# A change to a kernel

A Trainium2 kernel in raw Bass. Each change is traced through the code before it is run; then its result is given, and at the end why.

## The inputs

From the reference program:

~~~python
kernel_name = 'mk_gnn_resnorm_d4_gnn_r64_8779f1'
~~~

The reference program's inputs, by name, type and shape:

~~~text
x: float32 [50000, 256]
src: int32 [25000]
dst: int32 [25000]
edge_attr_3: float32 [25000, 3]
L0_gnn_W1: float32 [512, 512]
L0_gnn_b1: float32 [512]
L0_gnn_W2: float32 [512, 256]
L0_gnn_b2: float32 [256]
L1_gnn_W: float32 [256, 256]
L1_gnn_a_src: float32 [8, 32]
L1_gnn_a_dst: float32 [8, 32]
L1_gnn_edge_W: float32 [256, 3]
L1_gnn_edge_b: float32 [256]
L1_gnn_bias: float32 [256]
L2_gnn_Wv: float32 [256, 256]
L2_gnn_bv: float32 [256]
L2_gnn_wq: float32 [256]
L2_gnn_bq: float32 []
L2_gnn_wk: float32 [256]
L2_gnn_bk: float32 []
L3_gnn_W_conv: float32 [256, 128]
L3_gnn_b_conv: float32 [128]
L3_gnn_W_lin: float32 [128, 256]
L3_gnn_b_lin: float32 [256]
~~~

## The kernel

This version passes the check below. Parts that the changes do not touch are left out, as marked.

~~~python
from collections import namedtuple
from contextlib import ExitStack
import concourse.bass as bass
from concourse import mybir
F32 = mybir.dt.float32
F32R = mybir.dt.float32r
BF16 = mybir.dt.bfloat16
I32 = mybir.dt.int32
ALU = mybir.AluOpType
ACT = mybir.ActivationFunctionType
AX = mybir.AxisListType
P = 128
NODES = 50000
EDGES = 25000
FEAT = 256
HIDDEN = 512
# ... lines 17 to 21 left out
HC = HIDDEN // P
UNROLL = 4
TILES = -(-EDGES // (P * UNROLL)) * UNROLL
# ... lines 25 to 27 left out
MAP_COLS = -(-NODES // P)
PLAIN_COLS = NODES // P
TAIL = NODES - PLAIN_COLS * P
BATCH = 15
PIECE = 5
NOWHERE = 1 << 20
LOW = -1.0e30
EPS = 1e-5
Tile = namedtuple("Tile", "t slot pair turn")
ScanSpace = namedtuple("ScanSpace", "total between carry")
class Memory:
    pass
def tile_at(g, u, lag, unroll=UNROLL, tiles=TILES):
    t = g * unroll + (u - lag)
# ... lines 42 to 50 stand in the diff
        with eng.Fori(peeled, bodies) as g:
            for u in range(unroll):
                step(g, u)
    for u in range(lag):
        step(bodies + u // unroll, u % unroll)
def wait(eng, sem, value):
    if not (isinstance(value, int) and value <= 0):
        eng.wait_ge(sem, value)
def hold(eng, sem, value):
    if not (isinstance(value, int) and value <= 0):
        eng.wait_ge(sem, value)
        eng.nop(nofuse=True)
def col(ap, t, n=1):
    return ap[:, t:t + n] if isinstance(t, int) else ap[:, bass.ds(t, n)]
def tile_rows(ap, t):
    return ap[t * P:(t + 1) * P, :] if isinstance(t, int) else ap[bass.ds(t * P, P), :]
class Chain:
    def __init__(self, eng, sem, base=0):
        self.eng, self.sem, self.base, self.n = eng, sem, base, 0
    def __call__(self, ins):
        self.n += 1
        ins.then_inc(self.sem, 1)
        self.eng.wait_ge(self.sem, self.base + self.n)
# ... lines 74 to 86 left out
def build(nc, d, out):
    ctx = ExitStack()
    with ctx:
        def sb(name, shape, dt=F32):
            return ctx.enter_context(nc.sbuf_tensor(name, shape, dt))
        def dram(name, shape, dt=F32):
            return nc.dram_tensor(name, shape, dt).ap()
        bank = [ctx.enter_context(nc.psum_tensor(f"bank{i}", [P, 512], F32)) for i in range(8)]
# ... lines 95 to 139 left out
def weights(nc, d, m, sb):
    m.w1, m.w2 = sb("w1", [P, 2, 2 * FC, HIDDEN], F32R), sb("w2", [P, 2, HC, FEAT], F32R)
# ... lines 142 to 149 left out
    rows = ("b2", "bias", "bv", "bl", "q_row", "k_row")
    m.b2, m.bias, m.bv, m.res_bias, m.q_row, m.k_row = (sb(n + "_all", [P, FEAT]) for n in rows)
# ... lines 152 to 155 left out
    with (ctx, nc.Block() as block):
# ... lines 157 to 160 left out
        w1, w2 = tmp("w1", [P, 2 * FC, HIDDEN]), tmp("w2", [P, HC, FEAT])
# ... lines 162 to 166 left out
        stats = tmp("bias_stats", [P, 6])
# ... lines 168 to 171 left out
        loads = [
# ... lines 173 to 176 left out
            (m.bias[:], d.L1_bias.partition_broadcast(P)),
# ... lines 178 to 184 left out
        def _(sp):
            with nc.allow_non_contiguous_dma("columns of small vectors"):
                for to, frm in loads:
                    sp.dma_start(to, frm).then_inc(s.load_done, 16)
            sp.wait_ge(s.parts_done, 1)
            sp.dma_start(m.b1_parts[:], b1_split[:].rearrange("o k n -> o (k n)")).then_inc(s.parts_in, 16)
            for to, parts in ((m.res_parts, res_split), (m.bias_parts, bias_split), (m.bv_parts, bv_split)):
                sp.dma_start(to[:], parts[:].rearrange("o k n -> o (k n)")).then_inc(s.parts_in, 16)
# ... lines 193 to 220 left out
        def _(dve):
            link = Chain(dve, s.dve_chain)
            def split(row, parts, n):
                link(dve.tensor_copy(parts[:, 0, :], row))
                link(dve.tensor_tensor(rest[:, 0:n], row, parts[:, 0, :], ALU.subtract))
                link(dve.tensor_copy(parts[:, 1, :], rest[:, 0:n]))
                link(dve.tensor_tensor(rest[:, 0:n], rest[:, 0:n], parts[:, 1, :], ALU.subtract))
                return dve.tensor_copy(parts[:, 2, :], rest[:, 0:n])
            dve.wait_ge(s.load_done, 16 * len(loads))
            link(dve.tensor_tensor(w1[:, 0:FC, :], w1[:, 0:FC, :], w1[:, FC:2 * FC, :], ALU.subtract))
            dve.tensor_copy(m.w1[:, 0], w1[:])
            link(dve.tensor_copy(m.w2[:, 0], w2[:]))
            dve.tensor_tensor(m.w1[:, 1], w1[:], m.w1[:, 0].bitcast(F32), ALU.subtract)
            dve.tensor_tensor(m.w2[:, 1], w2[:], m.w2[:, 0].bitcast(F32), ALU.subtract)
# ... lines 235 to 243 left out
            link(dve.bn_stats(stats[:], m.bias[:]))
            dve.nop(nofuse=True)
            link(dve.bn_aggr(m.bias_mv[:], stats[:]))
            dve.tensor_scalar(m.bias_var_eps[:], m.bias_mv[:, 1:2], EPS, None, ALU.add)
            link(split(b1_row[:], b1_split, HIDDEN))
            link(split(m.bias[0:1, :], bias_split, FEAT))
# ... lines 250 to 309 left out
def structure(nc, d, m, outer):
# ... lines 311 to 314 left out
    with ctx:
        def sb(name, shape, dt=F32):
            return ctx.enter_context(nc.sbuf_tensor(name, shape, dt))
# ... lines 318 to 330 left out
        with nc.Block() as block:
            @block.sync
            def _(sp):
                for to, frm, off in flat:
                    sp.dma_start(to[:], frm[off:off + EPAD].rearrange("(b r e) -> r b e", b=BLOCKS, e=P))\
# ... lines 336 to 354 left out
            def _(dve):
# ... lines 356 to 358 left out
                for to, frm in ((dst, dst_i), (prev, prev_i), (nxt, next_i), (src, src_i), (eid, id_i)):
                    ins = dve.tensor_copy(to[:], frm[:])
# ... lines 361 to 400 left out
            def _(pe):
# ... lines 402 to 405 left out
                        ins = pe.transpose(m.bank[2 + k // 2][0:HEADS, at:at + ROWS], opens[:, b, k, :],
                                           m.ident[0:ROWS, 0:ROWS])
                ins.then_inc(s.opens_ready, 1)
                scan_rows_pe(pe, m, s, w, 1, 0, False)
                scan_rows_pe(pe, m, s, w, 1, 1, True)
                pe.wait_ge(s.cols_ready, 1)
                for k, rows in enumerate(cols):
                    for b in range(BLOCKS):
                        at = (k % 2) * TILES + b * ROWS
                        ins = pe.transpose(m.bank[4 + k // 2][:, at:at + ROWS], rows[:, b, :],
                                           m.ident[0:ROWS, 0:ROWS])
                ins.then_inc(s.cols_done, 1)
def load_key(sp, m, s, key, k):
    hold(sp, s.sel_done, k.t - (UNROLL - 1))
# ... lines 420 to 448 stand in the diff
             "zero_done", "map_staged"] + NORM_SEMS
    rings = ["src_in", "dst_in", "key_in", "src_out", "state_out", "map_out"]
    ctx, s = phase(nc, "edge_mlp", names, rings)
    with ctx:
        def sb(name, shape, dt=F32):
            return ctx.enter_context(nc.sbuf_tensor("mlp_" + name, shape, dt))
        idx = sb("idx", [P, UNROLL, 2], I32)
        map_at, map_val = sb("map_at", [P, UNROLL], I32), sb("map_val", [P, UNROLL], I32)
        xs, xd = sb("xs", [P, UNROLL, FEAT]), sb("xd", [P, UNROLL, FEAT])
        key = sb("key", [P, UNROLL, P + 1])
        x_high, x_low = sb("x_high", [P, 2, 2 * FEAT], F32R), sb("x_low", [P, 2, 2 * FEAT], F32R)
        h_high, h_low = sb("h_high", [P, 2, HIDDEN], F32R), sb("h_low", [P, 2, HIDDEN], F32R)
        same, cont = sb("same", [P, UNROLL, P], F32R), sb("cont", [P, UNROLL, P])
        aggT = sb("aggT", [P, 2, HC, P])
        a_high, a_low = sb("a_high", [P, 2, HC, P], F32R), sb("a_low", [P, 2, HC, P], F32R)
        res, y, rows = sb("res", [P, UNROLL, FEAT]), sb("y", [P, UNROLL, FEAT]), sb("rows", [P, UNROLL, FEAT])
        v = norm_space(sb)
        p_tr, p_hid, p_agg, p_out = (m.bank[2 * i:2 * i + 2] for i in range(4))
        with nc.Block() as block:
            @block.gpsimd
            def _(pool):
# ... lines 470 to 493 left out
                                                bounds_check=NODES - 1, oob_is_err=False)\
                            .then_inc(s.map_out[k.slot], 16)
                    if k := tile_at(g, u, 1):
                        hold(pool, s.dst_in[k.slot], 16 * (k.turn + 1))
                        hold(pool, s.y_done, k.t - (UNROLL - 1))
                        pool.tensor_tensor(res[:, k.slot, :], xd[:, k.slot, :], m.b2[:], ALU.add).then_inc(s.res_done, 1)
                run_steps(pool, step, 1)
                for slot in range(UNROLL):
                    pool.wait_ge(s.map_out[slot], 16 * (TILES // UNROLL))
            @block.sync
            def _(sp):
                def step(g, u):
                    if k := tile_at(g, u, 0):
                        load_key(sp, m, s, key, k)
# ... lines 508 to 517 stand in the diff
            @block.tensor
            def _(pe):
                def products(out_ap, high, low, w, start):
                    for c in range(len(high)):
                        for j, (a, b) in enumerate(((high[c], w[:, 0, c, :]), (high[c], w[:, 1, c, :]), (low[c], w[:, 0, c, :]))):
                            ins = pe.matmul(out_ap, a, b, start=start and c == 0 and j == 0,
                                            stop=c == len(high) - 1 and j == 2)
                    return ins
                def step(g, u):
                    if k := tile_at(g, u, 0):
                        pe.wait_ge(s.src_in[k.slot], 16 * (k.turn + 1))
                        pe.wait_ge(s.dst_in[k.slot], 16 * (k.turn + 1))
                        wait(pe, s.low_done, k.t - 1)
                        for c in range(FC):
# ... lines 532 to 535 left out
                        ins.then_inc(s.tr_done, 1)
                    if k := tile_at(g, u, 1):
                        wait(pe, s.relu_low_done, k.t - 1)
                        pe.matmul(p_hid[k.pair][:], m.ones3[:], m.b1_parts[:], start=True, stop=False)
                        pe.wait_ge(s.low_done, k.t + 1)
                        cut = [slice(c * P, (c + 1) * P) for c in range(2 * FC)]
                        products(p_hid[k.pair][:], [x_high[:, k.pair, c] for c in cut], [x_low[:, k.pair, c] for c in cut],
                                 m.w1, False).then_inc(s.hid_done, 1)
                    if k := tile_at(g, u, 2):
                        pe.wait_ge(s.relu_low_done, k.t + 1)
                        pe.wait_ge(s.sel_done, k.t + 1)
                        wait(pe, s.carry_done, k.t - 1)
                        for c in range(HC):
                            for part in (h_high, h_low):
# ... lines 550 to 567 stand in the diff
                        act.copy(x_high[:, k.pair, :], p_tr[k.pair][:]).then_inc(s.high_done, 1)
                    if k := tile_at(g, u, 1):
# ... lines 570 to 594 stand in the diff
                        dve.scalar_tensor_tensor(y[:, k.slot, :], p_out[k.pair][:, 0:FEAT], col(m.rdeg, k.t),
                                                 res[:, k.slot, :], ALU.mult, ALU.add).then_inc(s.y_done, 1)
# ... lines 597 to 614 stand in the diff
    alpha, beta, gamma = out
    bm, bv = m.bias_mv[0:n, 0:1], m.bias_mv[0:n, 1:2]
    dve.wait_ge(s.aff_root, base + 1)
    link(dve.reciprocal(r1, root))
    link(dve.scalar_tensor_tensor(t, mean, bm, cov, ALU.mult, ALU.subtract))
    link(dve.tensor_tensor(t, t, r1, ALU.mult))
    link(dve.tensor_tensor(u, r1, r1, ALU.mult))
    link(dve.tensor_tensor(u, u, var, ALU.mult))
    link(dve.scalar_tensor_tensor(u, t, -2.0, u, ALU.mult, ALU.add))
    dve.tensor_scalar(cov, u, bv, None, ALU.add).then_inc(s.aff_ask, 1)
    link(dve.tensor_tensor(t, r1, mean, ALU.mult))
    link(dve.tensor_scalar(t, t, bm, -1.0, ALU.add, ALU.mult))
    dve.wait_ge(s.aff_root, base + 2)
    link(dve.reciprocal(beta, root))
# ... lines 629 to 633 left out
    link(dve.reciprocal(r3, root))
def affine_roots(act, s, m, n, base, var, cov, root):
    for k, v in enumerate((var, cov, cov)):
        act.wait_ge(s.aff_ask, base + k + 1)
        act.activation(root, v, ACT.Sqrt, bias=m.eps[0:n]).then_inc(s.aff_root, 1)
def untouched_nodes(nc, d, m, out, n, first, tiles, unroll, batch, piece):
    main = tiles > 1
    pieces, slots = unroll // piece, min(2 * piece, unroll)
    names = ["seen", "dve_chain", "aff_ask", "aff_root", "scalars_done", "scaled", "tr_done", "evac_done",
             "proj_done", "bn_done", "mv_done", "root_done", "recip_done", "rows_done", "bn2_done",
# ... lines 644 to 646 left out
    with ctx:
        tag = "main_" if main else "tail_"
        def sb(name, shape, dt=F32):
            return ctx.enter_context(nc.sbuf_tensor(tag + name, shape, dt))
        xin = sb("xin", [n, unroll, FEAT])
        stats, junk = sb("stats", [n, 2, 6]), sb("junk", [n, 2, FEAT])
# ... lines 653 to 656 left out
        ystats, mv = sb("ystats", [n, 2, 6]), sb("mv", [n, 2, 2])
        root, rstd, shift = sb("root", [n, 2, 1]), sb("rstd", [n, 2, 1]), sb("shift", [n, 2, 1])
# ... lines 659 to 661 left out
        x_at = d.x[first:first + n * tiles, :].rearrange("(p k) f -> p (k f)", p=n)
        out_at = out[first:first + n * tiles, :].rearrange("(p k) f -> p (k f)", p=n)
        def at(g, u, lag):
            return tile_at(g, u, lag, unroll, tiles)
        def steps(eng, step, lag):
            run_steps(eng, step, lag, unroll, tiles)
        def batch_of(g, u, lag):
            v = u - lag
            return g * (unroll // batch) + v // batch, v % unroll // batch, v % batch
# ... lines 671 to 674 left out
        with nc.Block() as block:
            @block.sync
            def _(sp):
                def step(g, u):
                    if (k := at(g, u, 0)) and u % piece == 0:
                        hold(sp, s.x3_done, k.t - unroll + piece)
# ... lines 681 to 683 left out
                    if (k := at(g, u, B + 3)) and v % piece == piece - 1:
                        slot = (v % slots) // piece
                        hold(sp, s.rows_done, k.t + 1)
# ... lines 687 to 691 left out
                stores = tiles // piece
# ... lines 693 to 695 left out
            def _(pool):
# ... lines 697 to 704 left out
                def put_away(t, slot, turn):
# ... lines 706 to 708 left out
                    to = m.idx_l1[:, t - 5:t - 4, 0] if isinstance(t, int) else m.idx_l1[:, bass.ds(t - 5, 1), 0]
                    pool.tensor_copy(to, pos[:, slot:slot + 1])
                def step(g, u):
                    if u % 2 == 1:
                        j = u // 2
                        look_up(g * (unroll // 2) + j, j % 5, g * (unroll // 10) + j // 5)
                if main:
                    steps(pool, step, 0)
                    done = tiles // 2
# ... lines 718 to 723 left out
            def _(act):
                def step(g, u):
# ... lines 726 to 728 left out
                    if k := at(g, u, B):
# ... lines 730 to 732 left out
                        act.activation(x3[:, k.pair, :], xin[:, k.slot, :], ACT.Identity,
                                       bias=aff[:, slot, 2, i:i + 1], scale=aff[:, slot, 0, i:i + 1])\
# ... lines 735 to 740 left out
                    if k := at(g, u, B + 2):
                        act.wait_ge(s.mv_done, k.t + 1)
                        wait(act, s.recip_done, k.t - 1)
                        act.activation(root[:, k.pair, :], mv[:, k.pair, 1:2], ACT.Sqrt, bias=m.eps[0:n])\
                           .then_inc(s.root_done, 1)
                    if k := at(g, u, B + 3):
                        v = u - (B + 3)
                        slot = v % slots
                        act.wait_ge(s.recip_done, k.t + 1)
                        if v % piece == 0:
                            wait(act, s.out_done[slot // piece], 16 * (k.t // (2 * piece)) if isinstance(k.t, int)
                                 else 16 * (g * (unroll // (2 * piece)) + v // (2 * piece)))
                        act.activation(yrows[:, slot, :], p_out[k.pair][0:n, 0:FEAT], ACT.Identity,
                                       bias=shift[:, k.pair, :], scale=rstd[:, k.pair, :]).then_inc(s.rows_done, 1)
                steps(act, step, B + 3)
            @block.tensor
            def _(pe):
                def step(g, u):
# ... lines 759 to 765 left out
                    if k := at(g, u, B + 2):
                        pe.wait_ge(s.evac_done, k.t + 1)
                        wait(pe, s.rows_done, k.t - 1)
# ... lines 769 to 775 left out
            def _(dve):
                def step(g, u):
                    if k := at(g, u, 0):
# ... lines 779 to 782 left out
                        dve.bn_stats(stats[:, k.pair, :], xin[:, k.slot, :]).then_inc(s.bn_done, 1)
                        dve.scalar_tensor_tensor(junk[:, k.pair, :], xin[:, k.slot, :], 1.0 / FEAT, m.bias[0:n], ALU.mult, ALU.mult,
                                                 accum_out=mom[:, slot, 2, i:i + 1])
                        hold(dve, s.bn_done, k.t + 1)
                        dve.bn_aggr(mom[:, slot, 0:2, i], stats[:, k.pair, :]).then_inc(s.seen, 1)
# ... lines 788 to 799 left out
                    if k := at(g, u, B):
                        _, slot, i = batch_of(g, u, B)
                        dve.wait_ge(s.scaled, k.t + 1)
                        dve.scalar_tensor_tensor(x3[:, k.pair, :], m.bias[0:n], aff[:, slot, 1, i:i + 1],
                                                 x3[:, k.pair, :], ALU.mult, ALU.add).then_inc(s.x3_done, 1)
                    if k := at(g, u, B + 2):
                        dve.wait_ge(s.proj_done, k.t + 1)
                        wait(dve, s.bn2_done, k.t - 1)
                        dve.bn_stats(ystats[:, k.pair, :], p_out[k.pair][0:n, 0:FEAT]).then_inc(s.bn2_done, 1)
                        wait(dve, s.root_done, k.t - 1)
                        hold(dve, s.bn2_done, k.t + 1)
                        dve.bn_aggr(mv[:, k.pair, :], ystats[:, k.pair, :]).then_inc(s.mv_done, 1)
                    if k := at(g, u, B + 3):
                        dve.wait_ge(s.root_done, k.t + 1)
                        wait(dve, s.rows_done, k.t - 1)
                        link = Chain(dve, s.norm_chain, k.t)
                        link(dve.reciprocal(rstd[:, k.pair, :], root[:, k.pair, :]))
                        dve.scalar_tensor_tensor(shift[:, k.pair, :], mv[:, k.pair, 0:1], -1.0, rstd[:, k.pair, :],
                                                 ALU.mult, ALU.mult).then_inc(s.recip_done, 1)
                steps(dve, step, B + 3)
def gather_pos(pool, m, s, k, to, table, idx, ready):
    pool.indirect_dma_start(to, None, table, bass.IndirectOffsetOnAxis(ap=idx, axis=0),
                            bounds_check=EPAD - 1, oob_is_err=False).then_inc(ready, 16)
def gat_scores(nc, d, m):
    names = ["idx_staged", "bn_done", "seen", "root_done", "recip_done", "scal_done", "put_done", "x1_done", "tr_done", "evac_done",
# ... lines 825 to 828 left out
    with ctx:
        def sb(name, shape, dt=F32):
            return ctx.enter_context(nc.sbuf_tensor("gs_" + name, shape, dt))
# ... lines 832 to 834 left out
        stats, mom, junk = sb("stats", [P, 2, 6]), sb("mom", [P, UNROLL, 3]), sb("junk", [P, 2, FEAT])
        root, rstd, scal = sb("root", [P, 2, 1]), sb("rstd", [P, 2, 1]), sb("scal", [P, UNROLL, 2])
# ... lines 837 to 841 left out
        with nc.Block() as block:
            @block.sync
            def _(sp):
# ... lines 845 to 858 left out
                run_steps(sp, step, 4)
# ... lines 860 to 862 left out
            def _(pool):
# ... lines 864 to 876 left out
                run_steps(pool, step, 0)
            @block.scalar
            def _(act):
                def step(g, u):
                    if k := tile_at(g, u, 1):
                        act.wait_ge(s.seen, k.t + 1)
                        wait(act, s.recip_done, k.t - 1)
                        act.activation(root[:, k.pair, :], mom[:, k.slot, 1:2], ACT.Sqrt, bias=m.eps[:]).then_inc(s.root_done, 1)
                    if k := tile_at(g, u, 2):
                        act.wait_ge(s.scal_done, k.t + 1)
                        wait(act, s.tr_done, k.t - 1)
                        act.activation(x1[:, k.pair, :], xs[:, k.slot, :], ACT.Identity, bias=scal[:, k.slot, 1:2],
                                       scale=scal[:, k.slot, 0:1]).then_inc(s.x1_done, 1)
# ... lines 890 to 899 left out
                run_steps(act, step, 4)
                affine_roots(act, s, m, P, 0, m.row_stat[:, 1, :], m.row_stat[:, 2, :], root_all[:])
            @block.tensor
            def _(pe):
                def step(g, u):
# ... lines 905 to 914 left out
                    if k := tile_at(g, u, 4):
# ... lines 916 to 925 left out
                        for i, (rows, wgt) in enumerate(linear):
                            pe.matmul(p_lin[k.pair][:, 0:HEADS], rows, wgt, start=i == 0, stop=i == len(linear) - 1)
# ... lines 928 to 931 left out
                run_steps(pe, step, 4)
            @block.vector
            def _(dve):
# ... lines 935 to 938 left out
                def step(g, u):
                    if k := tile_at(g, u, 1):
# ... lines 941 to 943 left out
                        dve.bn_stats(stats[:, k.pair, :], xs[:, k.slot, :]).then_inc(s.bn_done, 1)
                        dve.scalar_tensor_tensor(junk[:, k.pair, :], xs[:, k.slot, :], 1.0 / FEAT, m.bias[:], ALU.mult, ALU.mult,
                                                 accum_out=mom[:, k.slot, 2:3])
                        hold(dve, s.bn_done, k.t + 1)
                        dve.bn_aggr(mom[:, k.slot, 0:2], stats[:, k.pair, :]).then_inc(s.seen, 1)
                    if k := tile_at(g, u, 2):
                        dve.wait_ge(s.root_done, k.t + 1)
                        wait(dve, s.x1_done, k.t - (UNROLL - 1))
                        dve.reciprocal(rstd[:, k.pair, :], root[:, k.pair, :]).then_inc(s.recip_done, 1)
                        dve.wait_ge(s.recip_done, k.t + 1)
                        dve.scalar_tensor_tensor(scal[:, k.slot, 0:1], rstd[:, k.pair, :], col(m.untouched, k.t),
                                                 col(m.touched, k.t), ALU.mult, ALU.add)
                        dve.scalar_tensor_tensor(scal[:, k.slot, 1:2], mom[:, k.slot, 0:1], rstd[:, k.pair, :],
                                                 col(neg_un, k.t), ALU.mult, ALU.mult).then_inc(s.scal_done, 1)
                        to = m.row_stat[:, :, k.t] if isinstance(k.t, int) else \
                            m.row_stat[:, :, bass.ds(k.t, 1)].rearrange("p k o -> p (k o)")
                        dve.tensor_copy(to, mom[:, k.slot, :]).then_inc(s.put_done, 1)
                    if k := tile_at(g, u, 4):
# ... lines 962 to 970 left out
                        to = m.score[:, k.t, :] if isinstance(k.t, int) else \
                            m.score[:, bass.ds(k.t, 1), :].rearrange("p o h -> p (o h)")
                        dve.tensor_tensor(to, red[:, k.pair, :], p_lin[k.pair][:, 0:HEADS], ALU.add)\
                           .then_inc(s.score_done, 1)
                run_steps(dve, step, 4)
# ... lines 976 to 989 left out
def softmax_rows(dve, link, act_exp, m, s, w, score, run, spread, heads, n):
    scan_rows(dve, link, m, s, w, score, run, heads, n, "max")
    scan_rows(dve, link, m, s, w, run, spread, heads, n + 1, "back")
    link(dve.tensor_tensor(score, score, spread, ALU.subtract))
# ... lines 994 to 999 left out
        def sb(name, shape, dt=F32):
            return ctx.enter_context(nc.sbuf_tensor("sm_" + name, shape, dt))
# ... lines 1002 to 1049 left out
        def sb(name, shape, dt=F32):
            return ctx.enter_context(nc.sbuf_tensor("sq_" + name, shape, dt))
# ... lines 1052 to 1094 left out
def select(dve, m, s, key, same, cont, k, weight=None):
    dve.wait_ge(s.key_in[k.slot], 16 * (k.turn + 1))
    wait(dve, s.agg_done, k.t - (UNROLL - 1))
    dve.tensor_scalar(cont[:, k.slot, :], key[:, k.slot, 1:P + 1], key[:, k.slot, 0:1], None, ALU.is_equal)
    if weight is None:
        ins = dve.tensor_scalar(same[:, k.slot, :], key[:, k.slot, 1:P + 1], col(m.dst, k.t), None, ALU.is_equal)
    else:
        ins = dve.tensor_scalar(same[:, k.slot, :], key[:, k.slot, 1:P + 1], col(m.dst, k.t), col(weight, k.t),
                                ALU.is_equal, ALU.mult)
    ins.then_inc(s.sel_done, 1)
def carry_over(dve, s, aggT, cont, p_agg, k, chunks, user_done):
    dve.wait_ge(s.agg_done, k.t + 1)
    wait(dve, user_done, k.t - 1)
    dve.wait_ge(s.sel_done, k.t + 1)
    wait(dve, s.carry_done, k.t)
    for c in range(chunks):
        ins = dve.scalar_tensor_tensor(aggT[:, k.pair, c, :], cont[:, k.slot, :], aggT[:, 1 - k.pair, c, P - 1:P],
                                       p_agg[k.pair][:, c * P:(c + 1) * P], ALU.mult, ALU.add)
    ins.then_inc(s.carry_done, 1)
def gat_sum(nc, d, m):
    names = ["sel_done", "weigh_done", "agg_done", "carry_done", "y_done", "zero_done", "k_done"] + NORM_SEMS
    ctx, s = phase(nc, "gat_sum", names, ["key_in", "h_in", "own_in", "state_out"])
    with ctx:
        def sb(name, shape, dt=F32):
            return ctx.enter_context(nc.sbuf_tensor("gc_" + name, shape, dt))
        key, same, cont = sb("key", [P, UNROLL, P + 1]), sb("same", [P, UNROLL, P]), sb("cont", [P, UNROLL, P])
        h, own, msg = sb("h", [P, UNROLL, FEAT]), sb("own", [P, UNROLL, FEAT]), sb("msg", [P, 2, FEAT])
        aggT, junk, rows = sb("aggT", [P, 2, FC, P]), sb("junk", [P, 2, FEAT]), sb("rows", [P, UNROLL, FEAT])
        v = norm_space(sb)
        p_agg, p_y = m.bank[0:2], m.bank[2:2 + UNROLL]
        with nc.Block() as block:
            @block.sync
            def _(sp):
                def step(g, u):
                    if k := tile_at(g, u, 0):
                        load_key(sp, m, s, key, k)
                        hold(sp, s.weigh_done, k.t - (UNROLL - 1))
                        sp.dma_start(h[:, k.slot, :], tile_rows(m.h_src, k.t)).then_inc(s.h_in[k.slot], 16)
                    if k := tile_at(g, u, 2):
                        hold(sp, s.y_done, k.t - (UNROLL - 1))
                        sp.dma_start(own[:, k.slot, :], tile_rows(m.state[1], k.t)).then_inc(s.own_in[k.slot], 16)
                    if k := tile_at(g, u, 8):
                        hold(sp, s.rows_done, k.t + 1)
                        sp.dma_start(tile_rows(m.state[2], k.t), rows[:, k.slot, :]).then_inc(s.state_out[k.slot], 16)
                run_steps(sp, step, 8)
                for slot in range(UNROLL):
                    sp.wait_ge(s.state_out[slot], 16 * (TILES // UNROLL))
            @block.scalar
            def _(act):
                def step(g, u):
                    if k := tile_at(g, u, 6):
                        norm_root(act, m, s, v, k)
# ... lines 1147 to 1153 stand in the diff
                def step(g, u):
                    if k := tile_at(g, u, 4):
                        wait(pe, s.rows_done, k.t - (UNROLL - 1))
                        pe.matmul(p_y[k.slot][:, 0:FEAT], m.ones3[:], m.bias_parts[:], start=True, stop=False)
                        pe.wait_ge(s.own_in[k.slot], 16 * (k.turn + 1))
                        pe.matmul(p_y[k.slot][:, 0:FEAT], m.ident[:], own[:, k.slot, :], start=False, stop=False)
                        pe.wait_ge(s.carry_done, k.t + 1)
                        for c in range(FC):
                            ins = pe.matmul(p_y[k.slot][:, c * P:(c + 1) * P], aggT[:, k.pair, c, :], m.ident[:],
                                            start=False, stop=c == FC - 1)
                        ins.then_inc(s.y_done, 1)
                    if k := tile_at(g, u, 2):
                        pe.wait_ge(s.weigh_done, k.t + 1)
                        pe.wait_ge(s.sel_done, k.t + 1)
                        wait(pe, s.carry_done, k.t - 1)
                        for c in range(FC):
                            ins = pe.matmul(p_agg[k.pair][:, c * P:(c + 1) * P], msg[:, k.pair, c * P:(c + 1) * P],
                                            same[:, k.slot, :], start=True, stop=True)
                        ins.then_inc(s.agg_done, 1)
                run_steps(pe, step, 4)
            @block.vector
            def _(dve):
                dve.memset(aggT[:, 1, :, P - 1], 0.0).then_inc(s.zero_done, 1)
                dve.wait_ge(s.zero_done, 1)
                def step(g, u):
                    if k := tile_at(g, u, 8):
                        wait(dve, s.k_done, k.t - 1)
                        dve.wait_ge(s.rows_done, k.t + 1)
                        dve.scalar_tensor_tensor(junk[:, k.pair, :], rows[:, k.slot, :], 1.0, m.k_row[:], ALU.mult, ALU.mult,
                                                 accum_out=col(m.k_dst, k.t)).then_inc(s.k_done, 1)
                    if k := tile_at(g, u, 3):
                        carry_over(dve, s, aggT, cont, p_agg, k, FC, s.y_done)
                    if k := tile_at(g, u, 5):
                        dve.wait_ge(s.y_done, k.t + 1)
                        norm_stats(dve, s, v, p_y[k.slot][:, 0:FEAT], k)
                    if k := tile_at(g, u, 1):
                        select(dve, m, s, key, same, cont, k)
# ... lines 1191 to 1198 left out
                    if k := tile_at(g, u, 6):
                        norm_shift(dve, s, v, k)
                run_steps(dve, step, 8)
# ... lines 1202 to 1211 left out
def scalar_scores(nc, d, m):
    ctx, s = phase(nc, "scalar_scores", ["idx_staged", "scaled", "x2_done", "q_done"], ["x_in", "src_in", "x2_out"])
    with ctx:
        def sb(name, shape, dt=F32):
            return ctx.enter_context(nc.sbuf_tensor("ss_" + name, shape, dt))
# ... lines 1217 to 1219 left out
        with nc.Block() as block:
            @block.sync
            def _(sp):
# ... lines 1223 to 1228 left out
                run_steps(sp, step, 5)
# ... lines 1230 to 1232 left out
            def _(pool):
# ... lines 1234 to 1236 left out
                run_steps(pool, step, 0)
            @block.scalar
            def _(act):
                def step(g, u):
                    if k := tile_at(g, u, 3):
                        act.wait_ge(s.src_in[k.slot], 16 * (k.turn + 1))
                        wait(act, s.x2_done, k.t - 1)
                        act.activation(ax[:, k.pair, :], xs[:, k.slot, :], ACT.Identity, bias=col(gamma, k.t),
                                       scale=col(alpha, k.t)).then_inc(s.scaled, 1)
                run_steps(act, step, 3)
            @block.vector
            def _(dve):
                def step(g, u):
                    if k := tile_at(g, u, 4):
                        wait(dve, s.x2_out[k.slot], 16 * k.turn)
                        dve.wait_ge(s.scaled, k.t + 1)
                        dve.scalar_tensor_tensor(x2[:, k.slot, :], m.bias[:], col(beta, k.t), ax[:, k.pair, :],
# ... lines 1254 to 1258 left out
                run_steps(dve, step, 4)
def scalar_sum(nc, d, m):
    names = ["sel_done", "agg_done", "carry_done", "y_done", "zero_done", "scaled", "res_done"] + NORM_SEMS
    ctx, s = phase(nc, "scalar_sum", names, ["key_in", "x_in", "own_in", "state_out", "res_out"])
    with ctx:
        def sb(name, shape, dt=F32):
            return ctx.enter_context(nc.sbuf_tensor("sc_" + name, shape, dt))
        key, same, cont = sb("key", [P, UNROLL, P + 1]), sb("same", [P, UNROLL, P]), sb("cont", [P, UNROLL, P])
        xs, own = sb("xs", [P, UNROLL, FEAT]), sb("own", [P, UNROLL, FEAT])
        aggT, rows = sb("aggT", [P, 2, FC, P]), sb("rows", [P, UNROLL, FEAT])
        z, res = sb("z", [P, UNROLL, FEAT]), sb("res", [P, UNROLL, FEAT])
        v = norm_space(sb)
        p_agg, p_y = m.bank[0:2], m.bank[2:2 + UNROLL]
        with nc.Block() as block:
            @block.sync
            def _(sp):
                def step(g, u):
                    if k := tile_at(g, u, 0):
                        load_key(sp, m, s, key, k)
# ... lines 1278 to 1287 left out
                run_steps(sp, step, 9)
# ... lines 1289 to 1292 left out
            def _(pool):
                def step(g, u):
                    if k := tile_at(g, u, 8):
                        hold(pool, s.rows_done, k.t + 1)
                        hold(pool, s.res_out[k.slot], 16 * k.turn)
                        pool.tensor_tensor(res[:, k.slot, :], rows[:, k.slot, :], m.res_bias[:], ALU.add).then_inc(s.res_done, 1)
                run_steps(pool, step, 8)
            @block.scalar
            def _(act):
                def step(g, u):
                    if k := tile_at(g, u, 6):
                        norm_root(act, m, s, v, k)
                    if k := tile_at(g, u, 8):
                        wait(act, s.state_out[k.slot], 16 * k.turn)
                        act.wait_ge(s.rows_done, k.t + 1)
                        act.activation(z[:, k.slot, :], rows[:, k.slot, :], ACT.Copy, scale=col(m.dinv, k.t)).then_inc(s.scaled, 1)
# ... lines 1309 to 1315 stand in the diff
                def step(g, u):
                    if k := tile_at(g, u, 4):
                        wait(pe, s.rows_done, k.t - (UNROLL - 1))
                        pe.matmul(p_y[k.slot][:, 0:FEAT], m.ones3[:], m.bv_parts[:], start=True, stop=False)
                        pe.wait_ge(s.own_in[k.slot], 16 * (k.turn + 1))
                        pe.matmul(p_y[k.slot][:, 0:FEAT], m.ident[:], own[:, k.slot, :], start=False, stop=False)
                        pe.wait_ge(s.carry_done, k.t + 1)
                        for c in range(FC):
                            ins = pe.matmul(p_y[k.slot][:, 0:FEAT], aggT[:, k.pair, c, :], m.wv[:, c, :],
                                            start=False, stop=c == FC - 1)
                        ins.then_inc(s.y_done, 1)
                    if k := tile_at(g, u, 2):
                        pe.wait_ge(s.x_in[k.slot], 16 * (k.turn + 1))
                        pe.wait_ge(s.sel_done, k.t + 1)
                        wait(pe, s.carry_done, k.t - 1)
                        for c in range(FC):
                            ins = pe.matmul(p_agg[k.pair][:, c * P:(c + 1) * P], xs[:, k.slot, c * P:(c + 1) * P],
                                            same[:, k.slot, :], start=True, stop=True)
                        ins.then_inc(s.agg_done, 1)
                run_steps(pe, step, 4)
            @block.vector
            def _(dve):
                dve.memset(aggT[:, 1, :, P - 1], 0.0).then_inc(s.zero_done, 1)
                dve.wait_ge(s.zero_done, 1)
                def step(g, u):
                    if k := tile_at(g, u, 3):
                        carry_over(dve, s, aggT, cont, p_agg, k, FC, s.y_done)
                    if k := tile_at(g, u, 5):
                        dve.wait_ge(s.y_done, k.t + 1)
                        norm_stats(dve, s, v, p_y[k.slot][:, 0:FEAT], k)
                    if k := tile_at(g, u, 1):
                        select(dve, m, s, key, same, cont, k, m.attn2)
                    if k := tile_at(g, u, 6):
                        norm_shift(dve, s, v, k)
                run_steps(dve, step, 6)
def gcn(nc, d, m, out):
# ... lines 1352 to 1354 left out
    with ctx:
        def sb(name, shape, dt=F32):
            return ctx.enter_context(nc.sbuf_tensor("gn_" + name, shape, dt))
        idx, out_idx = sb("idx", [P, UNROLL], I32), sb("out_idx", [P, UNROLL], I32)
        key, same, cont = sb("key", [P, UNROLL, P + 1]), sb("same", [P, UNROLL, P]), sb("cont", [P, UNROLL, P])
        xs, own, res = sb("xs", [P, UNROLL, FEAT]), sb("own", [P, UNROLL, FEAT]), sb("res", [P, UNROLL, FEAT])
        ax, x3 = sb("ax", [P, 2, FEAT]), sb("x3", [P, 2, FEAT])
        aggT, totT = sb("aggT", [P, 2, FC, P]), sb("totT", [P, 2, FC, P])
        y, rows = sb("y", [P, UNROLL, FEAT]), sb("rows", [P, UNROLL, FEAT])
        v = norm_space(sb)
        p_agg, p_out = m.bank[0:2], m.bank[2:4]
        alpha, beta, gamma = (m.affine[:, 1, j, :] for j in range(3))
        with nc.Block() as block:
            @block.sync
            def _(sp):
                def step(g, u):
                    if k := tile_at(g, u, 0):
                        load_sources(sp, m, s, xs, s.scaled, k)
                    if k := tile_at(g, u, 2):
                        load_key(sp, m, s, key, k)
# ... lines 1375 to 1379 left out
                run_steps(sp, step, 5)
            @block.gpsimd
            def _(pool):
                def step(g, u):
                    if k := tile_at(g, u, 0):
                        overlay(pool, m, s, xs, idx, m.state[3], k)
                    if k := tile_at(g, u, 12):
# ... lines 1387 to 1389 left out
                        hold(pool, s.rows_done, k.t + 1)
                        pool.indirect_dma_start(out, bass.IndirectOffsetOnAxis(ap=out_idx[:, k.slot:k.slot + 1], axis=0),
                                                rows[:, k.slot, :], None, bounds_check=NODES - 1, oob_is_err=False)\
                            .then_inc(s.out_done[k.slot], 16)
                run_steps(pool, step, 12)
                for slot in range(UNROLL):
                    pool.wait_ge(s.out_done[slot], 16 * (TILES // UNROLL))
            @block.scalar
            def _(act):
                def step(g, u):
                    if k := tile_at(g, u, 10):
                        norm_root(act, m, s, v, k)
                    if k := tile_at(g, u, 3):
                        act.wait_ge(s.src_in[k.slot], 16 * (k.turn + 1))
                        wait(act, s.x3_done, k.t - 1)
                        act.activation(ax[:, k.pair, :], xs[:, k.slot, :], ACT.Identity, bias=col(gamma, k.t),
# ... lines 1406 to 1412 stand in the diff
                def step(g, u):
                    if k := tile_at(g, u, 7):
                        pe.wait_ge(s.total_done, k.t + 1)
                        wait(pe, s.y_done, k.t - 1)
                        for c in range(FC):
                            ins = pe.matmul(p_out[k.pair][:, 0:FEAT], totT[:, k.pair, c, :], m.w_gcn[:, c, :],
                                            start=c == 0, stop=c == FC - 1)
                        ins.then_inc(s.proj_done, 1)
                    if k := tile_at(g, u, 5):
                        pe.wait_ge(s.own_in[k.slot], 16 * (k.turn + 1))
                        wait(pe, s.total_done, k.t - 1)
                        for c in range(FC):
                            pe.transpose(p_agg[k.pair][:, FEAT + c * P:FEAT + (c + 1) * P],
                                         own[:, k.slot, c * P:(c + 1) * P], m.ident[:])
                        pe.wait_ge(s.x3_done, k.t + 1)
                        pe.wait_ge(s.sel_done, k.t + 1)
                        for c in range(FC):
                            ins = pe.matmul(p_agg[k.pair][:, c * P:(c + 1) * P], x3[:, k.pair, c * P:(c + 1) * P],
                                            same[:, k.slot, :], start=True, stop=True)
                        ins.then_inc(s.agg_done, 1)
                run_steps(pe, step, 7)
            @block.vector
            def _(dve):
                dve.memset(aggT[:, 1, :, P - 1], 0.0).then_inc(s.zero_done, 1)
                dve.wait_ge(s.zero_done, 1)
                def step(g, u):
                    if k := tile_at(g, u, 8):
                        dve.wait_ge(s.proj_done, k.t + 1)
                        dve.wait_ge(s.res_in[k.slot], 16 * (k.turn + 1))
                        wait(dve, s.rows_done, k.t - (UNROLL - 1))
                        dve.scalar_tensor_tensor(y[:, k.slot, :], p_out[k.pair][:, 0:FEAT], col(m.dinv, k.t),
                                                 res[:, k.slot, :], ALU.mult, ALU.add).then_inc(s.y_done, 1)
                    if k := tile_at(g, u, 6):
                        carry_over(dve, s, aggT, cont, p_agg, k, FC, s.total_done)
# ... lines 1447 to 1449 left out
                    if k := tile_at(g, u, 6):
                        dve.wait_ge(s.carry_done, k.t + 1)
                        wait(dve, s.proj_done, k.t - 1)
                        dve.tensor_tensor(totT[:, k.pair, :, :], aggT[:, k.pair, :, :],
                                          p_agg[k.pair][:, FEAT:2 * FEAT].rearrange("p (c n) -> p c n", c=FC), ALU.add)\
                           .then_inc(s.total_done, 1)
                    if k := tile_at(g, u, 4):
                        select(dve, m, s, key, same, cont, k)
                        dve.wait_ge(s.scaled, k.t + 1)
                        wait(dve, s.agg_done, k.t - 1)
                        dve.scalar_tensor_tensor(x3[:, k.pair, :], m.bias[:], col(beta, k.t), ax[:, k.pair, :],
                                                 ALU.mult, ALU.add).then_inc(s.x3_done, 1)
                    if k := tile_at(g, u, 10):
                        norm_shift(dve, s, v, k)
                run_steps(dve, step, 10)
# ... lines 1465 to 1501 left out
~~~

## The check

Each version is built for the chip and then run in the instruction-level simulator with its race detector on. The run must end, and the outputs must be finite and agree with the reference within bounds. A version can fail by a data race, a semaphore race, a deadlock, NaN or inf, wrong values, a read of memory that it has not written, or a refusal by the build. The simulator fills memory that was never written with NaN and refuses most reads of bytes that still belong to an earlier tile.

## Change 1, to the kernel above

~~~diff
--- before.py
+++ after.py
@@ -42,9 +42,9 @@
     if isinstance(g, int) and not 0 <= t < tiles:
         return None
     return Tile(t, (u - lag) % unroll, (u - lag) % unroll % 2, g + (u - lag) // unroll)
-def run_steps(eng, step, lag, unroll=UNROLL, tiles=TILES):
+def run_steps(eng, step, lag, unroll=UNROLL, tiles=TILES, peeled=None):
     bodies = tiles // unroll
-    peeled = min(bodies, -(-(lag + UNROLL) // unroll))
+    peeled = min(bodies, peeled or 1 + -(-lag // unroll))
     for j in range(peeled * unroll):
         step(j // unroll, j % unroll)
     if bodies > peeled:
@@ -420,29 +420,28 @@
     frm = m.dst_f[k.t * P:k.t * P + P + 1] if isinstance(k.t, int) else m.dst_f[bass.ds(k.t * P, P + 1)]
     sp.dma_start(key[:, k.slot, :], frm.partition_broadcast(P)).then_inc(s.key_in[k.slot], 16)
 NORM_SEMS = ["bn_done", "mv_done", "root_done", "recip_done", "shift_done", "rows_done"]
-NormSpace = namedtuple("NormSpace", "stats mv root rstd shift")
-def norm_space(sb, n=P):
-    return NormSpace(sb("ystats", [n, UNROLL, 6]), sb("mv", [n, UNROLL, 2]), sb("root", [n, UNROLL, 1]),
-                     sb("rstd", [n, UNROLL, 1]), sb("shift", [n, UNROLL, 1]))
+NormSpace = namedtuple("NormSpace", "ring stats mv root rstd shift")
+def norm_space(sb, n=P, ring=UNROLL):
+    return NormSpace(ring, sb("ystats", [n, ring, 6]), sb("mv", [n, ring, 2]), sb("root", [n, ring, 1]),
+                     sb("rstd", [n, ring, 1]), sb("shift", [n, ring, 1]))
 def norm_stats(dve, s, v, y, k):
     dve.bn_stats(v.stats[:, k.slot, :], y).then_inc(s.bn_done, 1)
     hold(dve, s.bn_done, k.t + 1)
     dve.bn_aggr(v.mv[:, k.slot, :], v.stats[:, k.slot, :]).then_inc(s.mv_done, 1)
 def norm_root(act, m, s, v, k, n=P):
-    wait(act, s.recip_done, k.t - (UNROLL - 1))
+    wait(act, s.recip_done, k.t - (v.ring - 1))
     act.wait_ge(s.mv_done, k.t + 1)
     act.activation(v.root[:, k.slot, :], v.mv[:, k.slot, 1:2], ACT.Sqrt, bias=m.eps[0:n]).then_inc(s.root_done, 1)
 def norm_shift(dve, s, v, k):
-    wait(dve, s.rows_done, k.t - (UNROLL - 1))
+    wait(dve, s.rows_done, k.t - (v.ring - 1))
     dve.wait_ge(s.root_done, k.t + 1)
     dve.reciprocal(v.rstd[:, k.slot, :], v.root[:, k.slot, :]).then_inc(s.recip_done, 1)
     dve.wait_ge(s.recip_done, k.t + 1)
     dve.scalar_tensor_tensor(v.shift[:, k.slot, :], v.mv[:, k.slot, 0:1], -1.0, v.rstd[:, k.slot, :],
                              ALU.mult, ALU.mult).then_inc(s.shift_done, 1)
-def norm_rows(act, s, v, rows, y, k):
+def norm_rows(act, s, v, to, y, k):
     act.wait_ge(s.shift_done, k.t + 1)
-    act.activation(rows[:, k.slot, :], y, ACT.Identity, bias=v.shift[:, k.slot, :], scale=v.rstd[:, k.slot, :])\
-       .then_inc(s.rows_done, 1)
+    act.activation(to, y, ACT.Identity, bias=v.shift[:, k.slot, :], scale=v.rstd[:, k.slot, :]).then_inc(s.rows_done, 1)
 def edge_mlp(nc, d, m):
     names = ["idx_staged", "tr_done", "high_done", "low_done", "hid_done", "relu_done", "relu_low_done", "sel_done",
              "agg_done", "carry_done", "agg_high_done", "agg_low_done", "proj_done", "res_done", "y_done",
@@ -508,10 +507,10 @@
                     if k := tile_at(g, u, 1):
                         hold(sp, s.src_in[k.slot], 16 * (k.turn + 1))
                         sp.dma_start(tile_rows(m.x_src, k.t), xs[:, k.slot, :]).then_inc(s.src_out[k.slot], 16)
-                    if k := tile_at(g, u, 6):
+                    if k := tile_at(g, u, 8):
                         hold(sp, s.rows_done, k.t + 1)
                         sp.dma_start(tile_rows(m.state[1], k.t), rows[:, k.slot, :]).then_inc(s.state_out[k.slot], 16)
-                run_steps(sp, step, 6)
+                run_steps(sp, step, 8)
                 for slot in range(UNROLL):
                     sp.wait_ge(s.src_out[slot], 16 * (TILES // UNROLL))
                     sp.wait_ge(s.state_out[slot], 16 * (TILES // UNROLL))
@@ -550,18 +549,18 @@
                                 ins = pe.matmul(p_agg[k.pair][:, c * P:(c + 1) * P], part[:, k.pair, c * P:(c + 1) * P],
                                                 same[:, k.slot, :], start=part is h_high, stop=part is h_low)
                         ins.then_inc(s.agg_done, 1)
-                    if k := tile_at(g, u, 3):
+                    if k := tile_at(g, u, 4):
                         pe.wait_ge(s.agg_low_done, k.t + 1)
                         wait(pe, s.y_done, k.t - 1)
                         products(p_out[k.pair][:, 0:FEAT], [a_high[:, k.pair, c, :] for c in range(HC)],
                                  [a_low[:, k.pair, c, :] for c in range(HC)], m.w2, True).then_inc(s.proj_done, 1)
-                run_steps(pe, step, 3)
+                run_steps(pe, step, 4)
             @block.scalar
             def _(act):
                 def step(g, u):
-                    if k := tile_at(g, u, 5):
+                    if k := tile_at(g, u, 7):
                         wait(act, s.state_out[k.slot], 16 * k.turn)
-                        norm_rows(act, s, v, rows, y[:, k.slot, :], k)
+                        norm_rows(act, s, v, rows[:, k.slot, :], y[:, k.slot, :], k)
                     if k := tile_at(g, u, 0):
                         act.wait_ge(s.tr_done, k.t + 1)
                         wait(act, s.hid_done, k.t - 1)
@@ -570,25 +569,36 @@
                         act.wait_ge(s.hid_done, k.t + 1)
                         wait(act, s.agg_done, k.t - 1)
                         act.activation(h_high[:, k.pair, :], p_hid[k.pair][:], ACT.Relu).then_inc(s.relu_done, 1)
-                    if k := tile_at(g, u, 2):
+                    if k := tile_at(g, u, 3):
                         act.wait_ge(s.carry_done, k.t + 1)
                         wait(act, s.proj_done, k.t - 1)
                         act.copy(a_high[:, k.pair, :, :], aggT[:, k.pair, :, :]).then_inc(s.agg_high_done, 1)
-                    if k := tile_at(g, u, 4):
+                    if k := tile_at(g, u, 5):
                         norm_root(act, m, s, v, k)
-                run_steps(act, step, 5)
+                run_steps(act, step, 7)
             @block.vector
             def _(dve):
                 dve.memset(aggT[:, 1, :, P - 1], 0.0).then_inc(s.zero_done, 1)
                 dve.wait_ge(s.zero_done, 1)
                 def step(g, u):
-                    if k := tile_at(g, u, 1):
-                        select(dve, m, s, key, same, cont, k)
+                    if k := tile_at(g, u, 4):
+                        dve.wait_ge(s.agg_high_done, k.t + 1)
+                        dve.tensor_tensor(a_low[:, k.pair, :, :], aggT[:, k.pair, :, :],
+                                          a_high[:, k.pair, :, :].bitcast(F32), ALU.subtract).then_inc(s.agg_low_done, 1)
+                    if k := tile_at(g, u, 2):
+                        dve.wait_ge(s.relu_done, k.t + 1)
+                        dve.scalar_tensor_tensor(h_low[:, k.pair, :], p_hid[k.pair][:], 0.0,
+                                                 h_high[:, k.pair, :].bitcast(F32), ALU.max, ALU.subtract)\
+                           .then_inc(s.relu_low_done, 1)
                     if k := tile_at(g, u, 0):
                         dve.wait_ge(s.high_done, k.t + 1)
                         dve.tensor_tensor(x_low[:, k.pair, :], p_tr[k.pair][:], x_high[:, k.pair, :].bitcast(F32),
                                           ALU.subtract).then_inc(s.low_done, 1)
-                    if k := tile_at(g, u, 4):
+                    if k := tile_at(g, u, 3):
+                        carry_over(dve, s, aggT, cont, p_agg, k, HC, s.agg_low_done)
+                    if k := tile_at(g, u, 6):
+                        norm_shift(dve, s, v, k)
+                    if k := tile_at(g, u, 5):
                         dve.wait_ge(s.proj_done, k.t + 1)
                         dve.wait_ge(s.res_done, k.t + 1)
                         wait(dve, s.rows_done, k.t - (UNROLL - 1))
@@ -597,18 +607,8 @@
                         dve.wait_ge(s.y_done, k.t + 1)
                         norm_stats(dve, s, v, y[:, k.slot, :], k)
                     if k := tile_at(g, u, 1):
-                        dve.wait_ge(s.relu_done, k.t + 1)
-                        dve.scalar_tensor_tensor(h_low[:, k.pair, :], p_hid[k.pair][:], 0.0,
-                                                 h_high[:, k.pair, :].bitcast(F32), ALU.max, ALU.subtract)\
-                           .then_inc(s.relu_low_done, 1)
-                    if k := tile_at(g, u, 2):
-                        carry_over(dve, s, aggT, cont, p_agg, k, HC, s.agg_low_done)
-                        dve.wait_ge(s.agg_high_done, k.t + 1)
-                        dve.tensor_tensor(a_low[:, k.pair, :, :], aggT[:, k.pair, :, :],
-                                          a_high[:, k.pair, :, :].bitcast(F32), ALU.subtract).then_inc(s.agg_low_done, 1)
-                    if k := tile_at(g, u, 4):
-                        norm_shift(dve, s, v, k)
-                run_steps(dve, step, 4)
+                        select(dve, m, s, key, same, cont, k)
+                run_steps(dve, step, 6)
 AFFINE_LINKS = 13
 def affine_scalars(dve, link, s, m, n, base, mean, var, cov, root, out, tmp):
     r1, r3, t, u = tmp
@@ -1147,7 +1147,7 @@
                     if k := tile_at(g, u, 7):
                         wait(act, s.state_out[k.slot], 16 * k.turn)
                         wait(act, s.k_done, k.t - (UNROLL - 1))
-                        norm_rows(act, s, v, rows, p_y[k.slot][:, 0:FEAT], k)
+                        norm_rows(act, s, v, rows[:, k.slot, :], p_y[k.slot][:, 0:FEAT], k)
                 run_steps(act, step, 7)
             @block.tensor
             def _(pe):
@@ -1309,7 +1309,7 @@
                     if k := tile_at(g, u, 7):
                         wait(act, s.res_done, k.t - (UNROLL - 1))
                         wait(act, s.scaled, k.t - (UNROLL - 1))
-                        norm_rows(act, s, v, rows, p_y[k.slot][:, 0:FEAT], k)
+                        norm_rows(act, s, v, rows[:, k.slot, :], p_y[k.slot][:, 0:FEAT], k)
                 run_steps(act, step, 8)
             @block.tensor
             def _(pe):
@@ -1406,7 +1406,7 @@
                                        scale=col(alpha, k.t)).then_inc(s.scaled, 1)
                     if k := tile_at(g, u, 11):
                         wait(act, s.out_done[k.slot], 16 * k.turn)
-                        norm_rows(act, s, v, rows, y[:, k.slot, :], k)
+                        norm_rows(act, s, v, rows[:, k.slot, :], y[:, k.slot, :], k)
                 run_steps(act, step, 11)
             @block.tensor
             def _(pe):
~~~

### Trace

1. Hunks in order.
   - `run_steps`: peel count formula, plus an optional `peeled`; reaches every pipelined loop.
   - Norm helpers: `ring` field in `NormSpace` (default UNROLL); `norm_root` and `norm_shift` wait on `v.ring - 1`; `norm_rows` takes the finished destination AP.
   - `edge_mlp` sync: store of `rows` goes from lag 6 to 8.
   - `edge_mlp` tensor: projection (`a_high`, `a_low`, `p_out`) from lag 3 to 4.
   - `edge_mlp` scalar: `norm_rows` 5→7, `a_high` copy 2→3, `norm_root` 4→5.
   - `edge_mlp` vector: reordered; `a_low` 2→4, `h_low` 1→2, carry 2→3, shift 4→6, y and stats 4→5, select stays 1 but comes last.
   - `gat_sum`, `scalar_sum`, `gcn`: calls pass `rows[:, k.slot, :]`.

2. Peel count. For unroll 4, old `ceil((lag+4)/4)` equals new `1 + ceil(lag/4)`: lag 8 gives 3 both ways, lag 4 gives 2, lag 0 gives 1. `TILES` is ceil(25000/512)*4 = 196, so 49 bodies. The smallest dynamic tile is peeled*4 - lag, at least 4, so a dynamic wait such as `k.t - (UNROLL - 1)` is never negative.

3. Does `untouched_nodes` change? There unroll differs. If unroll is 30 (the value is in left-out lines; 390 plain columns divide by it), lag 18 peeled 1 body before and peels 2 now; lag 0 still peels 1. The second body then runs with an integer `g`. The out wait gives `16 * (k.t // 10)` for integers and `16 * (g*3 + v//10)` otherwise; at g=1, u=0, v=-18, t=12: 16*1 against 16*(3-2)=16. Equal. The tail has one tile, so `min(bodies, ...)` gives 1 body if its unroll is 1. Some branches there are left out; only the number of unrolled bodies moves. This closes on the printed lines.

4. Norm helpers. All printed `norm_space(sb)` calls take ring 4, so `v.ring - 1` is the former 3 and shapes are unchanged. `to` is `rows[:, k.slot, :]`, the same [128, 256] AP as formerly formed inside. The four printed callers are all converted. SBUF does not grow.

5. `edge_mlp`, data order, with loop position i.
   PE does transpose(i), hid(i-1), agg(i-2), proj(i-4). ACT does rows(i-7), high(i), relu(i-1), a_high(i-3), root(i-5). DVE does a_low(i-4), h_low(i-2), x_low(i), carry(i-3), shift(i-6), y(i-5), select(i-1). SP stores i-8.

6. Is `a_low[pair]` overwritten while proj of tile t-2 reads it? DVE's `a_low` block has no direct wait on `proj_done`. It does `dve.wait_ge(s.agg_high_done, k.t + 1)`, and the ACT copy of tile t came after `wait(act, s.proj_done, k.t - 1)`, which is proj(t-2). With t=10: proj_done ≥ 9 means tiles 0 to 8 are projected. Closed transitively. `a_high` is covered by the same wait, since proj(t-2) itself waited for agg_low(t-2), the DVE reader.

7. Can carry(t) overwrite `aggT[pair]` before a_low(t-2) has read it, now that a_low is a separate block? In DVE step 12, a_low(8) comes first and carry(9) later. Carry(9) waits `user_done` = `agg_low_done` ≥ 8, tiles 0 to 7; tile 7 is the former user of pair 1. a_low(7) was issued in step 11. ACT's copy of tile 7 precedes a_low(7) by `agg_high_done`. The carry column in `aggT[1 - k.pair]` belongs to tile 8, covered by `carry_done` ≥ 9. Tile 0 reads pair 1, whose column P-1 the memset filled. Closed.

8. `h_low` at lag 2. `dve.wait_ge(s.relu_done, k.t + 1)` orders it after ACT, whose relu waited `agg_done` ≥ t-1, so agg(t-2) has finished reading the pair. Does PE write `p_hid[pair]` too early? hid(t+2) waits `relu_low_done` ≥ t+1, which includes tile t. No PSUM overlap: both the DVE and ACT reads of that bank precede the write.
   `x_low` is as before: high(t) waits hid(t-2), and transpose(t+2) waits low(t).

9. Other banks. agg(t) waits `carry_done` ≥ t-1, tile t-2, so DVE's read of `p_agg[pair]` is over. proj(t) waits `y_done` ≥ t-1, so `p_out[pair]` has been read. These keep a bank from being touched by two engines at once, which the Trainium skill's PSUM page says the hardware does not arbitrate.

10. select after carry: `same` and `cont` of slot t%4 held tile t-4. `agg_done` ≥ t-3 covers PE's read. carry(t-4) read `cont`; in step i, t=i-1, and carry(i-5) was issued at step i-2. Carry(i-3), just ahead in the same step, waited `carry_done` ≥ i-3, so carry(i-5) is complete. In step 4, t=3, nothing is reused; in step 5, t=4 needs agg(0) and carry(0), issued at PE step 2 and DVE step 3. Closed.

11. Norm slots with longer lags. y(t) waits `rows_done` ≥ t-3, so rows(t-4) has read y, `shift` and `rstd`; by its chain root(t-4) has read `mv`. shift(t-4) on DVE came at step t+2, y(t) at t+5. `root` waits `recip_done` ≥ t-3. For rows, ACT waits `state_out` ≥ 16*turn: tile 11 needs 32, the stores of tiles 3 and 7. Closed.

12. Deadlock over the new order, DVE step i, each wait against its producer.
   - a_low(i-4): ACT step i-1, from carry(i-4), DVE step i-1.
   - h_low(i-2): relu at ACT step i-1, hid at PE step i-1, low(i-2) at DVE step i-2.
   - x_low(i): ACT step i needs rows(i-7), shift at DVE step i-1; then transpose(i), so PE step i-1 must end: agg(i-3) needs h_low(i-3), DVE step i-1, and select(i-3), step i-2; proj(i-5) needs a_low(i-5), step i-1. ACT step i-1 must end: a_high(i-4) needs carry at DVE step i-1, root(i-6) needs stats at DVE step i-1.
   - carry(i-3): agg at PE step i-1. shift(i-6): root at ACT step i-1. y(i-5): proj at PE step i-1.
   - select(i-1): key load at SP step i-1, behind the store of i-10 at most, rows at ACT step i-3.
   Every producer lies in an earlier DVE step, so there is no cycle.

13. Pool against the later y. res(i-1) holds `y_done` ≥ i-4, tile i-5, at DVE step i. Gather(i) for transpose(i) comes after Pool step i-1, which needs y(i-6) from DVE step i-1. Still one step ahead, so closed. The waits ahead of the gathers are left out and unchanged; a wait there on `tr_done`, `src_out` or `res_done` of tile i-4 would have producers far enough back. SP's `rows_done` hold for tile i-8 uses ACT step i-1, and src_out(i-4), issued in SP step i-3, is not behind it.

14. Ends and counts. Drain steps use integer bodies 49 and up, where `tile_at` returns None past tile 195. SP drains 8, ACT 7, DVE 6, PE 4, each its largest lag, so tile 195 completes everywhere. Each semaphore total stays 196 and each `state_out` total 16*49. All printed compute semaphores keep a single incrementing engine, and each DMA slot semaphore has one transfer outstanding.

15. Weighing. The riskiest new access is the detached write of `a_low` against the projection of two tiles earlier; `wait(act, s.proj_done, k.t - 1)` before the copy that DVE waits for closes it. The reordering forms no cycle. The forecast is a pass, with the remaining doubt in the left-out Pool and `untouched_nodes` lines.

Verdict before the run: it passes the check (chance of passing: 88 in 100).

### Result

The version passed the check.

## Why change 1 passed

A near version deadlocked:

~~~text
DeadlockException: Deadlock detected!
simulate(): machine quiescent with 7 timeline(s) still parked — deadlock:
  Core 0: DVE waits for ACT, ACT waits for DVE.
  The program has branches, so an instruction said to be still to come may never run.
  Core 0: DVE is stuck at I-2008 (TensorTensor, kernel.py:595): edge_mlp_high_done (Sem102) is 6 and must be >= 7. ACT I-1705 (TensorCopy, kernel.py:567) would add 1, but comes 2 instructions after I-1702, where ACT is stuck; 9 more instructions would add to it.
[cut]
~~~

From that version to this one:

~~~diff
--- before.py
+++ after.py
@@ -508,8 +508,8 @@
                         hold(sp, s.src_in[k.slot], 16 * (k.turn + 1))
                         sp.dma_start(tile_rows(m.x_src, k.t), xs[:, k.slot, :]).then_inc(s.src_out[k.slot], 16)
-                    if k := tile_at(g, u, 7):
+                    if k := tile_at(g, u, 8):
                         hold(sp, s.rows_done, k.t + 1)
                         sp.dma_start(tile_rows(m.state[1], k.t), rows[:, k.slot, :]).then_inc(s.state_out[k.slot], 16)
-                run_steps(sp, step, 7)
+                run_steps(sp, step, 8)
                 for slot in range(UNROLL):
                     sp.wait_ge(s.src_out[slot], 16 * (TILES // UNROLL))
@@ -559,5 +559,5 @@
             def _(act):
                 def step(g, u):
-                    if k := tile_at(g, u, 6):
+                    if k := tile_at(g, u, 7):
                         wait(act, s.state_out[k.slot], 16 * k.turn)
                         norm_rows(act, s, v, rows[:, k.slot, :], y[:, k.slot, :], k)
@@ -576,5 +576,5 @@
                     if k := tile_at(g, u, 5):
                         norm_root(act, m, s, v, k)
-                run_steps(act, step, 6)
+                run_steps(act, step, 7)
             @block.vector
             def _(dve):
~~~

The likeliest break was the order between ACT and DVE inside one pipeline step of `edge_mlp`. ACT begins a step with `norm_rows`, which waits `act.wait_ge(s.shift_done, k.t + 1)`, and only afterwards copies `x_high`, incrementing `high_done`. DVE waits on `high_done` for `x_low` before it reaches `norm_shift`, at `tile_at(g, u, 6)`.

The near version put `norm_rows` at lag 6 as well. At step 6 ACT then needs the shift of tile 0 from DVE's step 6, while DVE's step 6 first needs the seventh `high_done` from ACT, which stands behind that wait. The message shows this: `edge_mlp_high_done` "is 6 and must be >= 7", and ACT I-1705 would add 1 but comes 2 instructions after I-1702, where ACT is stuck. The printed part does not name the wait of I-1702; the `shift_done` wait is likely.

Here `if k := tile_at(g, u, 7):` makes ACT ask at step i for tile i-7, whose shift DVE issued at step i-1. `run_steps(act, step, 7)` drains the longer lag. The kernel before the change had the same one-step gap, with shift at 4 and rows at 5. The rule comes from the code: a wait at the head of one in-order stream must not need an instruction that stands, in another stream, behind a wait for an increment which the first stream issues only later.

On a chip. No chip run of this version is shown, and a pass in the simulator leaves that open.

The trace in hindsight. No step that the verdict rests on is false. Step 14's total of 196 holds for the semaphores that count once per tile, not for `zero_done`, which the single memset raises to 1. Step 3's sample at u=0 is a step at which that wait is skipped, since with a piece of 5 the guard `if v % piece == 0:` fails for v=-18; at u=3, v=-15, t=15 both forms again give 16. Step 12 decided the case: "ACT step i needs rows(i-7), shift at DVE step i-1" is exactly the edge that closes into a cycle at lag 6. Recounted for i=7, ACT needs shift(0), issued at DVE step 6. Step 15 ranks the `a_low` write as riskiest, while the near run shows the tight place was this lag; step 12 had covered it. Steps 3 and 13 rested partly on left-out lines, step 3 on a supposed unroll of 30; the pass settles for the simulator that the longer peel and the Pool waits do no harm. The sole run evidence for the cycle is the near version's message, cut before it names ACT's wait.

To carry over. When stage lags or block order change in a pipeline of in-order engines, write for each wait the producer's step and its place in that step; where both engines' blocks fall in the same step, check whether the producer stands behind something the waiting engine issues only later.
